# A change to a kernel

A Trainium2 kernel in Tile. Each change is traced through the code before it is run; then its result is given, and at the end why.

## The inputs

From the reference program:

~~~python
kernel_name = 'mk_seq_preln_d4_jaxref_r8_2dfd1f'
~~~

The reference program's inputs, by name, type and shape:

~~~text
L0_attn_x: float32 [4, 1024, 128]
L0_attn_Wq: float32 [128, 128]
L0_attn_Wk: float32 [128, 128]
L0_attn_Wv: float32 [128, 128]
L0_attn_Wb: float32 [128, 8]
L0_attn_ln_w: float32 [128]
L0_attn_ln_b: float32 [128]
L0_ffn_W1: float32 [128, 512]
L0_ffn_b1: float32 [512]
L0_ffn_quantum_phases: float32 [512]
L0_ffn_quantum_weights_real: float32 [512]
L0_ffn_quantum_weights_imag: float32 [512]
L0_ffn_W2: float32 [512, 128]
L0_ffn_b2: float32 [128]
L1_attn_W_Q: float32 [128, 128]
L1_attn_W_KV: float32 [128, 256]
L1_attn_W1: float32 [128, 128]
L1_attn_b1: float32 [128]
L1_attn_W2: float32 [128, 128]
L1_attn_b2: float32 [128]
L1_ffn_gate_w: float32 [128, 8]
L1_ffn_gate_b: float32 [8]
L1_ffn_expert_w: float32 [8, 128, 128]
L1_ffn_expert_b: float32 [8, 128]
L2_attn_Wq: float32 [128, 128]
L2_attn_bq: float32 [128]
L2_attn_Wk: float32 [128, 128]
L2_attn_bk: float32 [128]
L2_attn_Wv: float32 [128, 1024]
L2_attn_bv: float32 [1024]
L2_attn_gamma: float32 [128]
L2_attn_beta: float32 [128]
L2_ffn_W_r: float32 [128, 128]
L2_ffn_W_k: float32 [128, 128]
L2_ffn_W_v: float32 [128, 128]
L2_ffn_mu_r: float32 [128]
L2_ffn_mu_k: float32 [128]
L3_attn_q_w: float32 [128, 128]
L3_attn_k_w: float32 [128, 128]
L3_attn_v_w: float32 [128, 128]
L3_attn_out_w: float32 [128, 128]
L3_attn_out_b: float32 [128]
L3_ffn_w_gate: float32 [8, 128]
L3_ffn_w1: float32 [8, 128, 64]
L3_ffn_w2: float32 [8, 64, 128]
L3_ffn_w3: float32 [8, 128, 64]
L3_ffn_sw1: float32 [128, 128]
L3_ffn_sw2: float32 [128, 128]
L3_ffn_sw3: float32 [128, 128]
L3_ffn_expert_bias: float32 [8]
~~~

## The kernel

This version passes the check below. Parts that the changes do not touch are left out, as marked.

~~~python
import math
from contextlib import ExitStack
import concourse.bass as bass
import concourse.tile as tile
from concourse import mybir
from concourse._compat import with_exitstack
from concourse.masks import make_identity
F32 = mybir.dt.float32
AF = mybir.ActivationFunctionType
ALU = mybir.AluOpType
AX = mybir.AxisListType
PSUM = bass.MemoryType.PSUM
P = 128
NB, SEQ, D = 4, 1024, 128
TPB = SEQ // P
# ... lines 16 to 20 left out
class Net:
# ... lines 22 to 57 left out
    def tok(self, t, n=P):
# ... lines 59 to 72 left out
    def layernorm(self, twice=None):
        tc = self.tc
        with tc.tile_pool(name="ln", bufs=2) as pool, tc.tile_pool(name="ln_ps", bufs=4, space=PSUM) as ps:
# ... lines 76 to 81 left out
    def ln_moments(self, pool, b, twice=None):
# ... lines 83 to 85 left out
        s, q = self.ahead.pop(b)
# ... lines 87 to 101 left out
    def ln_roots(self, pool, bs):
# ... lines 103 to 106 left out
        for b in bs:
            del self.ahead[b]
        rs, nm = (pool.tile([P, len(bs), TPB], F32, tag=f"{t}{len(bs)}", name=t) for t in ("rs", "nm"))
        own = slice(bs[0], bs[-1] + 1)
        nc.scalar.activation(rs, self.sums[:, 1, own, :], AF.Sqrt, bias=self.eps, scale=1.0 / D)
        nc.vector.reciprocal(rs, rs)
        nc.vector.scalar_tensor_tensor(nm, self.sums[:, 0, own, :], -0.5, rs, ALU.mult, ALU.mult)
# ... lines 114 to 141 left out
    def ln_scale(self, pool, ps, b, by, twice=None):
# ... lines 143 to 145 left out
        for n in range(TPB // 4):
# ... lines 147 to 149 left out
            dst = self.tok(b * TPB + 4 * n, 512)
# ... lines 151 to 163 left out
    def l0_attn_load(self):
        nc = self.nc
        w = self.const.tile([P, 264], F32, tag="wkvb", name="wkvb")
# ... lines 167 to 170 left out
    def l0_attn(self):
        nc, tc = self.nc, self.tc
        wkvb, wq, ln_w, ln_b = self.l0
        H, HD, C = 8, 16, 32
        NS, LAG = SEQ // C, 15
        PARTS = (1, 4, 8, 12, 16, 20, 24, 28, 31)
        mm = nc.tensor.matmul
        tok = self.xnT.rearrange("p (c r) -> p c r", r=P)
        with ExitStack() as c_:
# ... lines 180 to 182 left out
            ld = dram.tile([NS, NB, H, C, C], F32, tag="ld", name="ld")
            td = dram.tile([NS, NB, H, C, C], F32, tag="td", name="td")
# ... lines 185 to 197 left out
            vk = one.tile([P, NS, H, 2 * HD], F32, tag="vk", name="vk")
            beta = one.tile([P, NS, H], F32, tag="beta", name="beta")
            rn = one.tile([P, NS, H], F32, tag="rn", name="rn")
            kns = ring(LAG + 2, [P, H, C], "kn")
# ... lines 202 to 205 left out
            pick = one.tile([P, 4, HD], F32, tag="pick", name="pick")
            bb = one.tile([P, NB], F32, tag="bb", name="bb")
            nbb = one.tile([P, NB], F32, tag="nbb", name="nbb")
            upper = one.tile([P, P], F32, tag="upper", name="upper")
            above = one.tile([P, C, C], F32, tag="above", name="above")
            clear(ups + kns)
            nc.gpsimd.memset(above, -1.0)
            nc.gpsimd.affine_select(
                out=above, in_=above, compare_op=ALU.is_gt, fill=0.0, base=0,
                pattern=[[-1, C], [1, C]], channel_multiplier=0,
            )
            def masks():
                nc.gpsimd.memset(bb, 1.0)
                band(bb, NB, 0, C, 0)
                nc.gpsimd.tensor_scalar_mul(nbb, bb, -1.0)
                nc.gpsimd.memset(upper, 1.0)
                band(upper.rearrange("p (b i) -> p b i", b=NB), NB, 0, C, C)
                nc.gpsimd.affine_select(
                    out=upper, in_=upper, compare_op=ALU.is_ge, fill=0.0, base=0,
                    pattern=[[1, P]], channel_multiplier=-1,
                )
            quarter = self.ident.rearrange("p (j v) -> p j v", j=4)
            nc.gpsimd.tensor_copy(pick, quarter[:, :, 0:HD])
            clear(Ss)
            for S in Ss:
                nc.gpsimd.tensor_scalar_mul(
                    S.rearrange("p g b (j v) -> p (g b) j v", j=4),
                    quarter[:, :, HD:].unsqueeze(1).to_broadcast([P, 2 * NB, 4, HD]), -1.0,
                )
            nc.gpsimd.memset(vk[:, 0:4, :, HD:], 0.0)
            clear(tbs)
            nc.gpsimd.memset(wqp, 0.0)
            nc.gpsimd.tensor_copy(wqp[:, :, 0:HD], wq.rearrange("p (h d) -> p h d", h=H))
            def heads(a):
                return a.rearrange("p (h d) -> p h d", h=H)
            def spread(a):
                return a.unsqueeze(2).to_broadcast([P, H, HD])
            psc = c_.enter_context(tc.tile_pool(name="dns", bufs=1, space=PSUM))
            ptp = c_.enter_context(tc.tile_pool(name="dnt", bufs=1, space=PSUM))
            psp = c_.enter_context(tc.tile_pool(name="dnu", bufs=1, space=PSUM))
            psm = c_.enter_context(tc.tile_pool(name="dnm", bufs=2, space=PSUM))
            sp = psp.tile([P, 2, NB, 64], F32, tag="sp", name="sp")
            z = ups[0].rearrange("p a b -> p (a b)")
            def no_state():
                for g in range(2):
                    mm(
                        sp[:, g].rearrange("p a b -> p (a b)"), lhsT=z[:, 0:P], rhs=z, start=g == 0, stop=True,
                        skip_group_check=True,
                    )
            kT, qs, Ls, Ts, late = {}, {}, {}, {}, {}
            wide = psc.tile([P, 4, 512], F32, tag="sc", name="wide")
            srs, snm, s_, q_ = (two.tile([P, NB, TPB], F32, tag=f"n{i}", name=f"n{i}", bufs=1) for i in range(4))
            def combine(lo, hi):
                own = slice(lo, hi)
                self.ln_combine(two, self.st0[:, :, own, :], s_[:, :, own], q_[:, :, own])
                rs = srs[:, :, own]
# ... lines 262 to 268 stand in the diff
                xns[i] = xn = two.tile([P, NB, D], F32, tag="xn", name="xn")
                for b in range(NB):
                    rows = self.x[:, b * TPB + i, :]
                    sl, bl = srs[:, b, i : i + 1], snm[:, b, i : i + 1]
                    if i < 2:
                        nc.scalar.activation(xn[:, b, :], rows, AF.Identity, bias=bl, scale=sl)
                    else:
                        nc.gpsimd.tensor_scalar(xn[:, b, :], rows, sl, bl, ALU.mult, ALU.add)
            def turn(i):
                xn = xns.pop(i)
                for b in range(NB):
                    nc.tensor.transpose(xp[:, b, :], xn[:, b, :], self.ident)
                nc.scalar.copy(
                    tok[:, 4 * i : 4 * i + 4].rearrange("p c (b t) -> p b c t", b=NB),
# ... lines 283 to 316 stand in the diff
                own = rn[:, lo:hi, :]
                nc.scalar.activation(own, own, AF.Sqrt)
                nc.vector.tensor_scalar_max(own, own, 1e-12)
                nc.vector.reciprocal(own, own)
            def score(w, r, use):
                sc = wide[:, :, 2 * P * use : 2 * P * use + 2 * P]
                for g in range(2):
                    for j in range(4):
                        hr = slice(32 * j, 32 * j + 32)
                        mm(sc[:, j, g * P : g * P + P], lhsT=w[hr, g, :], rhs=r[hr, g, :], start=True, stop=True)
                return sc.rearrange("p j (g t) -> p j g t", g=2)
            def flip(c):
                kn = kns[c % len(kns)]
                nc.gpsimd.tensor_mul(kn[:, :, 0:HD], vk[:, c, :, 0:HD], spread(rn[:, c, :]))
                nc.gpsimd.tensor_mul(vk[:, c, :, 0:HD], kn[:, :, 0:HD], spread(beta[:, c, :]))
                tp = ptp.tile([P, 2, 2, P], F32, tag="tp", name="tp")
                for i, t in enumerate((kn, vk[:, c])):
                    for g in range(2):
                        nc.tensor.transpose(
                            tp[:, i, g, :], t[:, 4 * g : 4 * g + 4, :].rearrange("p a b -> p (a b)"), self.ident
                        )
                yield
                kt = two.tile([P, 2, P], F32, tag="kt", name="kt", bufs=LAG + 1)
                nc.scalar.copy(kt, tp[:, 0])
                bt = two.tile([P, 2, P], F32, tag="bt", name="bt", bufs=3)
                nc.scalar.copy(bt, tp[:, 1])
                kT[c] = (kt, bt)
            def gram(c):
                kt, bt = kT[c]
                sc = score(kt, bt, 0)
                yield
                kk = two.tile([P, H, P], F32, tag="kk", name="kk")
                nc.scalar.copy(kk.rearrange("p (j g) t -> p j g t", g=2), sc)
                for b in range(NB):
                    r = slice(C * b, C * b + C)
                    nc.sync.dma_start(ld[c, b].rearrange("h s t -> s h t"), kk[r, :, r])
                if c % 4 == 3:
                    Ls[c // 4] = L = two.tile([P, C, C], F32, tag="L", name="L", bufs=3)
                    nc.sync.dma_start(L, ld[c - 3 : c + 1].rearrange("c b h s t -> (c b h) s t"))
            def solve(n, part):
# ... lines 357 to 359 left out
                T, L = Ts[n], Ls[n]
# ... lines 361 to 370 left out
                if part == 7:
                    nc.vector.memset(T.rearrange("p a b -> p (a b)")[:, 0 : C * C : C + 1], 1.0)
                    nc.sync.dma_start(td[4 * n : 4 * n + 4].rearrange("c b h s t -> (c b h) s t"), T)
                    del Ls[n]
            def by_turns(runs):
                while runs:
                    runs = [r for r in runs if next(r, self) is not self]
                    yield
            def fetch(c):
                tb = tbs[c % len(tbs)]
                for b in range(NB):
                    r = slice(C * b, C * b + C)
                    nc.sync.dma_start(tb[r, :, r], td[c, b].rearrange("h s t -> s h t"))
            def query(n, g):
                if g == 0:
                    qs[n] = two.tile([P, 4, 2, P], F32, tag="qp", name="qp")
                pq = ptp.tile([P, 2, 2, P], F32, tag="tp", name="pq").rearrange("p a b c -> p (a b c)")
                mm(
                    pq, lhsT=wqp[:, 4 * g : 4 * g + 4, :].rearrange("p a b -> p (a b)"),
                    rhs=tok[:, 4 * n : 4 * n + 4], start=True, stop=True,
                )
                nc.scalar.copy(qs[n][:, :, g, :], pq.rearrange("p (c t) -> p c t", c=4))
            def apply(c):
                tb = tbs[c % len(tbs)]
                wp = psm.tile([P, 2, P], F32, tag="sm", name="wp")
                for g in range(2):
                    for j in range(4):
                        mm(
                            wp[32 * j : 32 * j + 32, g, :], lhsT=vk[:, c, 4 * g + j, :], rhs=tb[:, 2 * j + g, :],
# ... lines 400 to 402 left out
            def with_state(out, w, g, start=True):
                for b in range(NB):
                    r = slice(C * b, C * b + C)
                    mm(out[r, g, :], lhsT=w[:, g, r], rhs=Ss[c % 2][:, g, b, :], start=start, stop=True, skip_group_check=not start)
            def attend(c):
                sc = score(kT[c][0], qs[c // 4][:, c % 4], 1)
                mt = two.tile([P, H, P], F32, tag="mt", name="mt")
                nc.vector.tensor_mul(
                    mt.rearrange("p (j g) t -> p j g t", g=2), sc,
                    upper.unsqueeze(1).unsqueeze(2).to_broadcast([P, 4, 2, P]),
                )
                del kT[c]
                return mt
# ... lines 416 to 434 left out
            def norm(n):
                o, mv, rs = outs.pop(n)
# ... lines 437 to 445 left out
            def every(k):
                n = (slot - k) // 4
                return (n,) if (slot - k) % 4 == 0 and 0 <= n < NS // 4 else ()
            parts = {}
            for n in range(NS // 4):
                for i in range(8):
                    when = 4 * n - 10 + i
                    if n == 0:
                        when = -10 + i // 2
                    elif n == 1:
                        when = -6 + i
                    parts.setdefault(when, {}).setdefault(n, []).append(i)
            def several(n, own):
                for i in own:
                    yield from solve(n, i)
            for b in range(NB):
                for i in range(TPB):
                    nc.vector.bn_stats(self.st0[:, b, i, :], self.x[:, b * TPB + i, :])
                    if (b, i) == (NB - 1, 0):
                        combine(0, 1)
                        normalize(0)
                        turn(0)
                        project(0)
            combine(1, TPB)
            take_keys(0)
# ... lines 471 to 478 stand in the diff
                    next(first[c][k], None)
# ... lines 480 to 495 stand in the diff
            values(0)
            go(2, 1)
            normalize(2)
# ... lines 499 to 515 stand in the diff
                if 0 <= c + 2 < NS:
                    fetch(c + 2)
                for _ in cut:
                    pass
                if run:
                    mt = late.pop(c)
                    up = psm.tile([P, 2, 64], F32, tag="sm", name="up")
                    for g in range(2):
                        with_state(up, wus.pop(c) if g else wus[c], g)
                if 0 <= c + LAG + 1 < NS:
                    ahead.append(flip(c + LAG + 1))
                if 4 <= c + LAG < NS:
# ... lines 528 to 539 stand in the diff
                    ux = two.tile([P, 2, NB, 64], F32, tag="ux", name="ux")
                    for b in range(NB):
                        nc.scalar.mul(ux[:, :, b, :], up, nbb[:, b : b + 1])
                for step in ahead[0:1]:
                    next(step, None)
                if run:
                    u = ups[c % 2]
# ... lines 547 to 564 stand in the diff
                    for g in range(2):
                        mm(
                            sp[:, g].rearrange("p a b -> p (a b)"),
                            lhsT=kns[c % len(kns)][:, 4 * g : 4 * g + 4, :].rearrange("p a b -> p (a b)"),
                            rhs=ux[:, g].rearrange("p a b -> p (a b)"), start=False, stop=True, skip_group_check=True,
                        )
                    if c + 1 < NS:
                        for j in range(4):
                            r, d = slice(32 * j, 32 * j + HD), slice(HD * j, HD * j + HD)
                            nc.scalar.copy(Ss[(c + 1) % 2][r, :, :, d], sp[r, :, :, d])
                new = apply(c + 1) if 0 <= c + 1 < NS else None
                if run:
                    oT = psm.tile([P, 2, P], F32, tag="sm", name="oT")
                    for g in range(2):
                        for j in range(4):
                            mm(
                                oT[32 * j : 32 * j + 32, g, :], lhsT=u[:, 4 * g + j, :], rhs=mt[:, 2 * j + g, :],
                                start=True, stop=True,
                            )
                    ot = two.tile([P, 2, P], F32, tag="ot", name="ot")
                    nc.scalar.copy(ot, oT)
                if new is not None:
                    wus[c + 1] = wu = two.tile([P, 2, P], F32, tag="wu", name="wu")
                    nc.scalar.copy(wu, new)
                if 0 <= c + 2 < NS:
                    late[c + 2] = attend(c + 2)
                for g in range(2):
                    for i in every(g - 4):
                        query(i, g)
                if run:
                    op = psm.tile([P, 2, 64], F32, tag="sm", name="op")
                    for g in range(2):
                        with_state(op, qs[c // 4][:, c % 4], g, g == 0)
                    for g in range(2):
                        mm(
# ... lines 600 to 605 left out
                if 0 <= slot < TPB:
                    nc.gpsimd.tensor_add(of(slot), of(slot), ln_b.unsqueeze(1).to_broadcast([P, NB, D]))
                if slot in reloads:
                    reload(reloads.index(slot))
                if slot - 1 in reloads:
                    moments(reloads.index(slot - 1))
                if slot - 2 in reloads:
                    norm(reloads.index(slot - 2))
                if slot - 3 in reloads:
                    next_moments(reloads.index(slot - 3))
    def l0_ffn_load(self):
        W2 = self.w["L0_ffn_W2"]
        self.f0 = dict(
# ... lines 619 to 629 left out
    def l0_ffn(self, behind):
# ... lines 631 to 634 left out
        with ExitStack() as c_:
            ln = c_.enter_context(tc.tile_pool(name="f0l", bufs=2))
            few = c_.enter_context(tc.tile_pool(name="f0m", bufs=4))
            lps = c_.enter_context(tc.tile_pool(name="f0q", bufs=2, space=PSUM))
# ... lines 639 to 657 left out
            def chunk(n):
                act = two.tile([P, NF, 512], F32, tag="act", name="act")
                for c in range(NF):
                    hp = ph.tile([P, 512], F32, tag="hp", name="hp")
                    nc.tensor.matmul(
                        hp, lhsT=f["W1"][:, c * P : (c + 1) * P], rhs=self.tok(4 * n, 512), start=True, stop=True
# ... lines 664 to 711 left out
    def l1_attn(self):
# ... lines 713 to 716 left out
        with ExitStack() as c_:
# ... lines 718 to 722 left out
            def project(bs, few, ln, lps, ps):
                by = self.ln_roots(few, bs)
                if bs[0] == 0:
                    self.l1_mask(ln, mask)
                for b, m in zip(bs, by):
                    self.ln_scale(ln, lps, b, m)
                    for s in range(0, SEQ, 512):
                        for dst, cols in ((kT, slice(0, 128)), (vT, slice(128, 256))):
                            pp = ps.tile([P, 512], F32, tag="pp" if ps.name == "f0k" else "hp", name="pp")
                            nc.tensor.matmul(
                                pp, lhsT=wkv[:, cols], rhs=self.tok(b * TPB + s // P, 512), start=True, stop=True
                            )
                            at = dst[:, s // CH : (s + 512) // CH, b, :]
                            px = pp.rearrange("p (c t) -> p c t", t=CH)
                            if dst is kT:
                                nc.vector.tensor_copy(at, px)
                            else:
                                nc.scalar.copy(at, px)
            self.l0_ffn(project)
# ... lines 742 to 745 left out
        with tc.tile_pool(name="l1o", bufs=2) as two, tc.tile_pool(name="l1q", bufs=2, space=PSUM) as ps:
# ... lines 747 to 754 left out
            b2p = ps.tile([1, D], F32, tag="two", name="b2p", bufs=1)
# ... lines 756 to 758 left out
            bp = ps.tile([P, D], F32, tag="two", name="bp", bufs=1)
            nc.tensor.matmul(bp, lhsT=self.ones[0:1, :], rhs=b2r, start=True, stop=True)
            b2 = two.tile([P, D], F32, tag="b2", name="b2", bufs=1)
            nc.vector.tensor_copy(b2, bp)
            for n in range(NB * SEQ // 512):
                hp = ps.tile([P, 512], F32, tag="hp", name="hp")
                nc.tensor.matmul(hp, lhsT=qw, rhs=self.tok(4 * n, 512), start=True, stop=True)
# ... lines 766 to 783 left out
    def l1_rounds(self, keep, kT, vT, mask):
# ... lines 785 to 791 left out
        mm = nc.tensor.matmul
        bad = keep.tile([1, 1], mybir.dt.int32, tag="bad", name="bad")
        with ExitStack() as c_:
# ... lines 795 to 812 left out
            class Chunk:
# ... lines 814 to 821 left out
                def gram(self):
                    self.gp = sq(pgr, "gr")
                    mm(self.gp, lhsT=self.k, rhs=self.k, start=True, stop=True)
# ... lines 825 to 832 left out
                def h_corr(self, first):
                    if first:
                        self.hp = sq(php, "hp")
                    mm(self.hp, lhsT=self.dh, rhs=self.gam, start=first, stop=not first)
                def h_main(self, start, stop):
                    if start:
                        self.hp = sq(php, "hp")
                    mm(self.hp, lhsT=W1, rhs=self.k, start=start, stop=stop)
# ... lines 841 to 845 left out
                def dy_gram(self):
                    ep = sq(pgr, "gr")
                    mm(ep, lhsT=self.dy, rhs=self.dy, start=True, stop=True)
                    self.dlt = sq(two, "dlt")
                    nc.vector.tensor_mul(self.dlt, ep, mask)
                def y_corr(self):
                    self.yp = sq(pyp, "yp")
                    mm(self.yp, lhsT=self.dr, rhs=self.lam, start=True, stop=False)
                def y_main(self, start=False):
                    if start:
                        self.yp = sq(pgr, "gr")
                    mm(self.yp, lhsT=W2, rhs=self.a, start=start, stop=True)
# ... lines 858 to 873 left out
                def a_gram(self):
                    self.lp = sq(pgr, "gr")
                    mm(self.lp, lhsT=self.a, rhs=self.a, start=True, stop=True)
# ... lines 877 to 879 left out
                def dp_corr(self):
                    self.dp = sq(pyp, "dp")
                    mm(self.dp, lhsT=self.dlt, rhs=self.last_ar[:, 0:P], start=True, stop=False)
                def dp_main(self, start=False):
                    if start:
                        self.dp = sq(pgr, "gr")
                    mm(self.dp, lhsT=self.dy, rhs=W2T, start=start, stop=True)
# ... lines 887 to 905 left out
            q.gram()
# ... lines 907 to 921 left out
            for c in range(NC):
# ... lines 923 to 962 left out
                ahead("gram")
                ahead("gamma")
                u1 = sq(pyp, "dp")
                mm(u1, lhsT=q.kr, rhs=q.dh, start=True, stop=True)
# ... lines 967 to 971 left out
                mm(u2, lhsT=q.ar[:, 0:P], rhs=q.dr, start=True, stop=True)
                ahead("h_main", True, False)
                ub = ptr.tile([P, 2], F32, tag="tr", name="ub")
                mm(ub, lhsT=q.dh, rhs=both, start=True, stop=True)
# ... lines 976 to 981 left out
                mm(u3, lhsT=q.dr, rhs=q.ar, start=True, stop=True)
# ... lines 983 to 987 left out
            mm(tp, lhsT=self.ones[:, 0:1], rhs=most.rearrange("p c i q -> p (c i q)"), start=True, stop=True)
# ... lines 989 to 1002 left out
    def l1_steps(self, kT, vT):
# ... lines 1004 to 1007 left out
        with tc.tile_pool(name="stc", bufs=1) as one, tc.tile_pool(name="st", bufs=2) as two, tc.tile_pool(
# ... lines 1009 to 1020 left out
    def l1_step(self, ps, sb, k, v):
# ... lines 1022 to 1032 left out
        nc.scalar.activation(s, hp, AF.Sigmoid, bias=B1)
# ... lines 1034 to 1045 left out
        for i, t in enumerate((a, g, dy, k)):
# ... lines 1047 to 1071 left out
    def gates(self, pool, psum, w, bias, t0=0, n=NT):
        nc, E = self.nc, 8
        gp = psum.tile([P, n, E], F32, tag="gp", name="gp", bufs=1)
        for t in range(n):
            nc.tensor.matmul(gp[:, t, :], lhsT=self.tok(t0 + t), rhs=w, start=True, stop=True)
# ... lines 1077 to 1090 left out
    def l1_ffn(self):
# ... lines 1092 to 1094 left out
        with ExitStack() as c:
            ln = c.enter_context(tc.tile_pool(name="f1l", bufs=2))
            lps = c.enter_context(tc.tile_pool(name="f1q", bufs=2, space=PSUM))
# ... lines 1098 to 1103 left out
            ps = c.enter_context(tc.tile_pool(name="f1p", bufs=2, space=PSUM))
            def weights(b):
# ... lines 1106 to 1109 left out
                sm = one.tile([P, TPB], F32, tag="sm", name="sm")
                nc.vector.tensor_reduce(sm, g, axis=AX.X, op=ALU.add)
                z = one.tile([P, TPB], F32, tag="z", name="z")
                nc.vector.tensor_scalar(z, sm, 0.0, None, ALU.is_equal)
                nc.vector.tensor_add(sm, sm, z)
                nc.vector.reciprocal(sm, sm)
                nc.vector.tensor_mul(g, g, sm.unsqueeze(2).to_broadcast([P, TPB, E]))
                return g
            def biases(b, g):
# ... lines 1119 to 1122 left out
                for n in range(TPB // 4):
                    bp = ps.tile([P, 4, D], F32, tag="bp", name="bp", bufs=1)
                    nc.tensor.matmul(
                        bp.rearrange("p a b -> p (a b)"), lhsT=gT,
                        rhs=eb[:, 4 * n : 4 * n + 4, :].rearrange("p a b -> p (a b)"), start=True, stop=True,
                    )
                    self.add_four(b * TPB + 4 * n, bp)
            def tile_of(t, g):
                xs = self.x[:, t, :]
                eps = []
                for h in range(2):
                    ep = ps.tile([P, 4, D], F32, tag="ep", name="ep", bufs=3)
                    nc.tensor.matmul(
                        ep.rearrange("p a b -> p (a b)"), lhsT=self.tok(t),
# ... lines 1137 to 1157 left out
    def padded(self, pool, tag, src, H, HD):
# ... lines 1159 to 1161 left out
        nc.gpsimd.tensor_copy(t[:, :, 0:HD], src.rearrange("p (h d) -> p h d", h=H))
        return t
    def attentions(self):
# ... lines 1165 to 1168 left out
        LAG = 11
# ... lines 1170 to 1172 left out
        class Layer:
            def __init__(self, H, HD, scale, first, ws):
                self.H, self.HD, self.scale, self.first = H, HD, scale, first
# ... lines 1176 to 1178 left out
        with ExitStack() as c:
# ... lines 1180 to 1183 left out
            sm = c.enter_context(tc.tile_pool(name="ats", bufs=4, space=PSUM))
# ... lines 1185 to 1188 left out
            vp = sm.tile([P, P], F32, tag="sm", name="vp")
            nc.tensor.matmul(vp, lhsT=self.ones[0:1, :], rhs=row, start=True, stop=True)
            vrow = one.tile([P, P], F32, tag="vrow", name="vrow")
            nc.vector.tensor_copy(vrow, vp)
# ... lines 1193 to 1196 left out
            ends = M * TURNS + LAG + 1
# ... lines 1198 to 1201 left out
            cp = sm.tile([P, 1], F32, tag="sm", name="cp")
# ... lines 1203 to 1228 left out
            state = [dict(q=qring[m % 3], k=kring[m % 3]) for m in range(M)]
            batch = [dict() for _ in range(2 * NB)]
            for m, st in enumerate(state):
                L = st["L"] = two_ if m < three.first else three
# ... lines 1233 to 1237 left out
            def pair(name):
                return [pap.tile([P, 512], F32, tag="pa", name=name) for _ in range(2)]
# ... lines 1240 to 1251 left out
            def value(n):
                ba = batch[n]
                L, b = ba["L"], ba["b"]
                pv = products("pv", lambda i: self.tok(b * TPB + i), L.wv)
                cut = TPB // 2 * L.H
                v = [vring[n % 2][:, i * cut : i * cut + cut, 0 : L.HD] for i in range(2)]
                pv = [p.rearrange("p (i d) -> p i d", d=L.HD) for p in pv]
# ... lines 1259 to 1262 left out
                row = vrow.rearrange("p (h d) -> p h d", h=L.H).unsqueeze(1).to_broadcast([P, 4, L.H, L.HD])
# ... lines 1264 to 1270 left out
            def project(n, name):
                ba = batch[n]
                L, b = ba["L"], ba["b"]
                w_, col_ = (L.wk, L.kcol) if name == "k" else (L.wq, L.qcol)
                ba[name] = t = wide(name)
                pp = pair("pp")
                for i in range(2):
                    nc.tensor.matmul(pp[i], lhsT=w_, rhs=self.tok(b * TPB + 4 * i, 512), start=True, stop=True)
                lo, hi = halves(t)
                if col_ is None:
                    nc.scalar.copy(lo, pp[0])
                    nc.vector.tensor_copy(hi, pp[1])
                else:
                    nc.scalar.activation(lo, pp[0], AF.Identity, bias=col_)
                    if n < 2:
                        nc.scalar.activation(hi, pp[1], AF.Identity, bias=col_)
                    else:
                        nc.vector.tensor_scalar_add(hi, pp[1], col_)
            def spread(m, name):
                st = state[m]
                t, src, L = st[name], st["ba"][name], st["L"]
                for j in range(4):
                    h = 4 * st["g"] + j
                    nc.sync.dma_start(t[32 * j : 32 * j + L.HD, :], src[h * L.HD : (h + 1) * L.HD, :])
                if name == "q" and m >= 3:
# ... lines 1296 to 1299 left out
                    if three.first <= m < three.first + 3:
                        for j in range(4):
                            nc.sync.dma_start(
                                t[32 * j + L.HD : 32 * j + ONE, :].rearrange("p (a b) -> p a b", a=4),
# ... lines 1304 to 1342 left out
            def scan(m, turn, hp):
                st = state[m]
                i, n = turn // 2, turn % 2
                bm = maxima(m)
                pa = pair("pa")
                def score(j):
                    r = slice(32 * j, 32 * j + 32)
# ... lines 1350 to 1364 left out
            def scan_alone(m, turn):
                st = state[m]
                i, n = turn // 2, turn % 2
                bm = maxima(m)
                banks = [bank() for _ in range(4)] if n else pair("pa") + pair("pa")
                for j in range(4):
                    r = slice(32 * j, 32 * j + 32)
# ... lines 1372 to 1377 left out
            def weigh(m, turn, js, banks):
                st = state[m]
                n, kc = turn // TPB, turn % TPB
                es = st.setdefault("es", {})
                if turn not in es:
                    es[turn] = two.tile([P, 4, 512], F32, tag="es", name="es", bufs=3)
                for j, pb in zip(js, banks):
                    r = slice(32 * j, 32 * j + 32)
# ... lines 1386 to 1389 left out
                def exps():
                    for j, pb in zip(js, banks):
                        nc.scalar.activation(es[turn][:, j, :], pb, AF.Exp, scale=st["L"].scale)
                return exps
            def bank(name="pb"):
                return sm.tile([P, 512], F32, tag="sm", name=name)
            def gather(m, turn, alone):
                st = state[m]
                g, H = st["g"], st["L"].H
                n, kc = turn // TPB, turn % TPB
                if turn == 0:
                    st["oT"] = two.tile([P, SEQ], F32, tag="oT", name="oT")
                es, po = st["es"].pop(turn), bank("po")
# ... lines 1403 to 1407 left out
                own = st["oT"][:, n * 512 : (n + 1) * 512]
                if alone:
                    if kc == 0:
                        nc.vector.tensor_copy(own, po)
                    else:
                        nc.vector.tensor_add(own, po, own)
                elif kc == 0:
                    nc.scalar.copy(own, po)
                else:
                    part = two.tile([P, 512], F32, tag="part", name="part", bufs=3)
                    nc.scalar.copy(part, po)
                    nc.gpsimd.tensor_add(own, own, part)
            jobs = {}
            def at(turn, rnd, what, *args):
                jobs.setdefault((turn, rnd), []).append((what, args))
            def collect(m):
# ... lines 1424 to 1427 left out
                for j in range(4):
                    h = 4 * g + j
                    nc.sync.dma_start(ba["o"][h * L.HD : (h + 1) * L.HD, :], st["oT"][32 * j : 32 * j + L.HD, :])
                    nc.sync.dma_start(ba["s"][h : h + 1, :], st["oT"][32 * j + ONE : 32 * j + ONE + 1, :])
            def heads(n):
                ba = batch[n]
                b, H, HD = ba["b"], 8, 16
# ... lines 1435 to 1444 left out
                def turn():
                    ov = o.rearrange("p (s r) -> p r s", r=8)
                    tp = turned("tp2", lambda r: ov[:, r, :])
                    ob = wide("w0").rearrange("p (h r d) -> p h r d", h=H, r=8)
                    for i in range(2):
                        own = slice(4 * i, 4 * i + 4)
                        nc.vector.tensor_mul(
                            ob.rearrange("p h r d -> p r h d")[:, own], tp[i].rearrange("p (r h d) -> p r h d", r=4, h=H),
                            rec[:, own].unsqueeze(3).to_broadcast([P, 4, H, HD]),
                        )
                    nc.gpsimd.tensor_add(xs, xs, ob.rearrange("p h r d -> p h (r d)"))
                return weights, turn
            def mixed_heads(n):
                ba = batch[n]
                b, H, HD = ba["b"], 16, 8
# ... lines 1460 to 1464 left out
                four = [slice(0, 4), slice(4, 8)]
                def weights():
# ... lines 1467 to 1469 left out
                    for i, s in enumerate(four):
# ... lines 1471 to 1473 left out
                def turn():
                    tp = turned("tp2", lambda i: o[:, i * P : i * P + P])
                    for i, s in enumerate(four):
                        nc.vector.tensor_mul(
                            att[:, s].rearrange("p i (h d) -> p i h d", h=H), tp[i].rearrange("p (i h d) -> p i h d", i=4, h=H),
                            rec[:, s].unsqueeze(3).to_broadcast([P, 4, H, HD]),
                        )
# ... lines 1481 to 1484 left out
                def out():
                    pr = products("pr", lambda i: oo[:, i, :], a3["wo"])
                    for i, s in enumerate(four):
                        nc.vector.tensor_add(xs[:, s], pr[i].rearrange("p (i d) -> p i d", i=4), xs[:, s])
                return weights, turn, back, out
# ... lines 1490 to 1527 left out
            def flip(b, key):
                tp = turned("lt", lambda i: key["xn"][:, i, :])
                nc.scalar.copy(self.tok(b * TPB, 512), tp[0])
                nc.vector.tensor_copy(self.tok(b * TPB + 4, 512), tp[1])
            def shift(b, key, step, half):
                gp = nc.gpsimd
                xb = self.tok(b * TPB, SEQ)
# ... lines 1535 to 1539 left out
                own, prev, full = slice(at_, hi), slice(at_ - 1, hi - 1), slice(lo, hi)
                if step == 0:
                    gp.tensor_sub(k[:, own], xb[:, own], xb[:, prev])
# ... lines 1543 to 1546 left out
                elif step == 2:
                    gp.tensor_add(r[:, own], r[:, own], xb[:, prev])
                elif step == 3:
                    gp.tensor_scalar(k[:, full], k[:, full], mk, None, ALU.mult)
                else:
                    gp.tensor_add(k[:, own], k[:, own], xb[:, prev])
            def receptance(key):
                rp = products("rp", lambda i: key["mr"][:, i * P : i * P + P], wr)
                key["r"] = wide("w3")
                for r, p in zip(halves(key["r"]), rp):
# ... lines 1557 to 1565 left out
            def squares(key, half):
                s = slice(512 * half, 512 * half + 512)
                nc.gpsimd.tensor_mul(key["ka"][:, s], key["ka"][:, s], key["ka"][:, s])
            def values(key):
                vp = products("vp", lambda i: key["ka"][:, i * P : i * P + P], wh)
                for r, p in zip(halves(key["r"]), vp):
                    nc.vector.scalar_tensor_tensor(r, r, 1.0, p, ALU.add, ALU.mult)
# ... lines 1573 to 1577 left out
            def finish(n):
                for i, step in enumerate((heads if n < NB else mixed_heads)(n)):
                    at(batch[n]["last"] + LAG + 21 + 2 * i, 1, step)
            for n in range(2 * NB):
                L, t = batch[n]["L"], batch[n]["first"] * TURNS
                batch[n]["last"] = u = t + (L.G - 1) * TURNS
                if 0 < n < 2 * NB - 1:
                    at(u + 4, 1, project, n + 1, "k")
                    at(u + 7, 1, project, n + 1, "q")
                if n != 1:
                    at(t + 4, 1, value, n)
                at(u + LAG + TURNS + 2, 1, finish, n)
                if n < NB:
                    f, b, key = u + LAG + 23, n, [{}, {}]
# ... lines 1592 to 1597 left out
                    at(f + 12, 1, flip, b, key[0])
# ... lines 1599 to 1602 left out
                    at(f + 26, 1, squares, key[1], 0)
                    at(f + 26, 1, squares, key[1], 1)
                    at(f + 28, 1, values, key[1])
# ... lines 1606 to 1613 left out
                    at(f + 38, 1, flip, b, key[0])
            for m in range(M):
# ... lines 1616 to 1625 left out
                at(t + LAG + TURNS + 1, 1, collect, m)
            for i in range(2):
                at((three.first - 2 + 2 * i) * TURNS + LAG + 5, 1, sums_last, i)
            ready(0)
            for name in ("k", "q"):
                project(0, name)
                spread(0, name)
            for i, (what, args) in enumerate(((project, (1, "k")), (project, (1, "q")), (value, (1,)))):
                at(6 + i, 1, what, *args)
            for i, (what, args) in enumerate(((ready_v, (0,)), (ready_m, ()), (ready, (1,)), (ready, (2,)), (ready_v, (1,)))):
# ... lines 1636 to 1645 left out
            def flipped(b):
                tp = turned("lt", lambda i: normed[b][:, i, :])
                nc.scalar.copy(self.tok(b * TPB, 512), tp[0])
                nc.vector.tensor_copy(self.tok(b * TPB + 4, 512), tp[1])
# ... lines 1650 to 1654 left out
            def do(t, rnd):
                for what, args in jobs.pop((t, rnd), ()):
                    what(*args)
            t = 0
            while t < ends or jobs:
                w = t - LAG
# ... lines 1661 to 1681 left out
    def l2_attn_load(self):
        self.a2 = dict(
            wq=self.mat("L2_attn_Wq"), wk=self.mat("L2_attn_Wk"), wv=self.mat("L2_attn_Wv"),
            gamma=self.col("L2_attn_gamma"), beta=self.col("L2_attn_beta"),
# ... lines 1686 to 1692 left out
    def l3_attn_load(self):
        self.a3 = dict(
# ... lines 1695 to 1697 left out
    def l3_ffn_load(self):
# ... lines 1699 to 1702 left out
        self.f3 = dict(
            gate=self.mat("L3_ffn_w_gateT"), w13=w13,
# ... lines 1705 to 1708 left out
    def ranks(self, pool, s, n):
# ... lines 1710 to 1712 left out
        for i in range(n):
            for r, op in ((slice(0, i), ALU.is_ge), (slice(i + 1, n), ALU.is_gt)):
# ... lines 1715 to 1720 left out
    def l3_ffn(self):
        nc, tc, f = self.nc, self.tc, self.f3
        E, HID = 8, 64
        self.layernorm()
        with ExitStack() as c:
            one = c.enter_context(tc.tile_pool(name="f3c", bufs=1))
            two = c.enter_context(tc.tile_pool(name="f3", bufs=2))
            ps = c.enter_context(tc.tile_pool(name="f3p", bufs=2, space=PSUM))
            def shared(n):
                gp = ps.tile([P, 512], F32, tag="pa", name="gp_")
                nc.tensor.matmul(gp, lhsT=f["s1"], rhs=self.tok(4 * n, 512), start=True, stop=True)
                up = ps.tile([P, 512], F32, tag="pb", name="up")
                nc.tensor.matmul(up, lhsT=f["s3"], rhs=self.tok(4 * n, 512), start=True, stop=True)
# ... lines 1734 to 1745 left out
            score = self.gates(one, ps, f["gate"], None)
# ... lines 1747 to 1809 left out
            for q in range(NT * 2 // 4):
# ... lines 1811 to 1829 left out
                sg = two.tile([P, 4, HID], F32, tag="sg", name="sg")
                nc.scalar.activation(sg, ri[:, :, 0:HID], AF.Silu)
                nc.gpsimd.tensor_mul(sg, sg, ri[:, :, HID:])
                for i in range(4):
                    n = 4 * q + i
                    nc.tensor.matmul(
                        ph, lhsT=z[:, n, :, :].rearrange("p a b -> p (a b)"), rhs=sg[:, i, :],
# ... lines 1837 to 1850 left out
    def run(self):
# ... lines 1852 to 1860 left out
        self.layernorm(twice=(self.a2["gamma"], self.a2["beta"]))
# ... lines 1862 to 1864 left out
        for sl in (slice(TPB, 2 * TPB), slice(2 * TPB, 3 * TPB), slice(3 * TPB, 4 * TPB), slice(1, TPB), slice(0, 1)):
# ... lines 1866 to 1869 left out
def kernel(**inputs):
# ... lines 1871 to 1873 left out
    laid = dict(inputs)
# ... lines 1875 to 1884 left out
    for name, a in laid.items():
# ... lines 1886 to 1895 left out
~~~

## The check

Each version is built for the chip and then run in the instruction-level simulator with its race detector on. The run must end, and the outputs must be finite and agree with the reference within bounds. A version can fail by a data race, a semaphore race, a deadlock, NaN or inf, wrong values, a read of memory that it has not written, or a refusal by the build. The simulator fills memory that was never written with NaN and refuses most reads of bytes that still belong to an earlier tile. Tile gives a tile its slot at its first write; tiles of one tag take their slots in the order in which the code first writes them, while other ready work may be reordered; a deadlock over slots is found when the kernel is built.

## Change 1, to the kernel above

~~~diff
--- before.py
+++ after.py
@@ -262,7 +262,7 @@
                 nc.scalar.activation(rs, q_[:, :, own], AF.Sqrt, bias=self.eps, scale=1.0 / D)
                 nc.vector.reciprocal(rs, rs)
                 nc.vector.scalar_tensor_tensor(snm[:, :, own], s_[:, :, own], -0.5, rs, ALU.mult, ALU.mult)
-            xns, sgs, vs, sqs = {}, {}, {}, {}
+            xns, sgs, vs, sqs, vbs = {}, {}, {}, {}, {}
             xp = sp.rearrange("p a b c -> p (a b c)").rearrange("p (b t) -> p b t", b=NB)
             beside = wide[:, :, 2 * P :]
             def normalize(i):
@@ -283,34 +283,33 @@
                     xp.rearrange("p b (c t) -> p b c t", c=4),
                 )
             def project(i):
-                bp = psm.tile([P, 4, H], F32, tag="sm", name="bp")
+                vbs[i] = [psm.tile([P, 2, 136], F32, tag="sm", name="vp") for _ in range(2)]
                 for j in range(4):
-                    mm(beside[:, j, :], lhsT=tok[:, 4 * i + j], rhs=wkvb[:, 0:256], start=True, stop=True)
-                    mm(bp[:, j, :], lhsT=tok[:, 4 * i + j], rhs=wkvb[:, 256:264], start=True, stop=True)
-                sgs[i] = bp
+                    mm(beside[:, j, 0:P], lhsT=tok[:, 4 * i + j], rhs=wkvb[:, 0:P], start=True, stop=True)
+                    mm(vbs[i][j // 2][:, j % 2, :], lhsT=tok[:, 4 * i + j], rhs=wkvb[:, P:], start=True, stop=True)
             def take_keys(i):
                 c4 = slice(4 * i, 4 * i + 4)
                 nc.scalar.copy(vk[:, c4, :, 0:HD], beside[:, :, 0:P].rearrange("p c (h d) -> p c h d", h=H))
                 sqs[i] = sq = two.tile([P, 4, H, HD], F32, tag="on", name="sq", bufs=3)
                 nc.gpsimd.tensor_mul(sq, vk[:, c4, :, 0:HD], vk[:, c4, :, 0:HD])
+            def gate(i):
+                sgs[i] = sg = two.tile([P, 1024], F32, tag="mt", name="sg")[:, 0 : 4 * 136].rearrange("p (c d) -> p c d", c=4)
+                for k, vp in enumerate(vbs[i]):
+                    nc.scalar.activation(sg[:, 2 * k : 2 * k + 2, :], vp, AF.Sigmoid)
             def strengths(i):
-                nc.scalar.activation(beta[:, 4 * i : 4 * i + 4, :], sgs.pop(i), AF.Sigmoid)
-            def gate(i):
-                sg = two.tile([P, 1024], F32, tag="mt", name="sg")[:, 0 : 4 * P].rearrange("p (c d) -> p c d", c=4)
-                nc.scalar.activation(sg, beside[:, :, P:], AF.Sigmoid)
+                nc.vector.tensor_copy(beta[:, 4 * i : 4 * i + 4, :], sgs[i][:, :, P:])
+            def gated(i):
                 vs[i] = v = two.tile([P, 4, D], F32, tag="on", name="v", bufs=3)
-                nc.vector.tensor_mul(v, beside[:, :, P:], sg)
+                for k, vp in enumerate(vbs.pop(i)):
+                    own = slice(2 * k, 2 * k + 2)
+                    nc.vector.tensor_mul(v[:, own, :], vp[:, :, 0:P], sgs[i][:, own, 0:P])
+                del sgs[i]
             def values(i):
                 c4 = slice(4 * i, 4 * i + 4)
                 nc.gpsimd.tensor_mul(
                     vk[:, c4, :, HD:], vs.pop(i).rearrange("p c (h d) -> p c h d", h=H),
                     beta[:, c4, :].unsqueeze(3).to_broadcast([P, 4, H, HD]),
                 )
-            def take(i):
-                take_keys(i)
-                gate(i)
-                strengths(i)
-                values(i)
             def squares(i):
                 nc.vector.tensor_reduce(rn[:, 4 * i : 4 * i + 4, :], sqs.pop(i), axis=AX.X, op=ALU.add)
             def inverse_norms(lo, hi):
@@ -471,8 +470,10 @@
             normalize(1)
             squares(0)
             inverse_norms(0, 4)
+            gate(0)
             strengths(0)
             turn(1)
+            gated(0)
             first = [(flip(c), gram(c)) for c in range(4)]
             def go(c, k, end=False):
                 if end:
@@ -480,16 +481,13 @@
                 else:
                     next(first[c][k])
             go(0, 0)
-            gate(0)
             go(0, 0, True)
             go(1, 0)
             go(0, 1)
-            project(1)
             go(1, 0, True)
             go(0, 1, True)
             go(2, 0)
             go(1, 1)
-            take(1)
             go(2, 0, True)
             go(1, 1, True)
             go(3, 0)
@@ -499,17 +497,60 @@
             go(3, 0, True)
             go(2, 1, True)
             go(3, 1)
+            project(1)
+            go(3, 1, True)
+            take_keys(1)
+            squares(1)
+            inverse_norms(4, 8)
+            gate(1)
+            strengths(1)
+            gated(1)
             turn(2)
-            squares(1)
-            go(3, 1, True)
-            inverse_norms(4, 8)
-            pieces = dict(zip((-12, -11, -9, -7, -5, -3), range(2, TPB)))
+            takes = dict(zip((-12, -11, -9, -7, -6, -4), range(2, TPB)))
+            projects = {k - 1: i for k, i in takes.items()}
+            masks_at, norms = -10, {-10: (8, 16), -3: (16, NS)}
+            for slot in range(3 - LAG, -2):
+                c = slot
+                cut = by_turns([several(n, parts[slot][n]) for n in sorted(parts.get(slot, ()))])
+                for _ in cut:
+                    pass
+                if slot - 1 in takes:
+                    squares(takes[slot - 1])
+                if slot in norms:
+                    inverse_norms(*norms[slot])
+                f, g = flip(c + LAG + 1), gram(c + LAG) if c + LAG > 3 else None
+                if g:
+                    next(g)
+                next(f)
+                if g:
+                    next(g, None)
+                next(f, None)
+                if slot == 3 - LAG:
+                    values(1)
+                    project(2)
+                    normalize(3)
+                if slot - 1 in takes:
+                    values(takes[slot - 1])
+                if slot in takes:
+                    own = takes[slot]
+                    take_keys(own)
+                    gate(own)
+                    strengths(own)
+                    gated(own)
+                if slot in projects and slot > 2 - LAG:
+                    turn(projects[slot])
+                    project(projects[slot])
+                    if projects[slot] + 1 < TPB:
+                        normalize(projects[slot] + 1)
+                if slot == masks_at:
+                    masks()
+                for g in range(2):
+                    for i in every(g - 4):
+                        query(i, g)
             reloads = [NS - TPB - 1 + i for i in range(TPB - 1)] + [NS]
-            for slot in range(3 - LAG, NS + 4):
+            no_state()
+            for slot in range(-2, NS + 4):
                 c = slot
-                own = pieces.get(slot)
-                if slot == -2:
-                    no_state()
                 cut = by_turns([several(n, parts[slot][n]) for n in sorted(parts.get(slot, ()))])
                 run = 0 <= c < NS
                 ahead = []
@@ -528,12 +569,6 @@
                     ahead.append(gram(c + LAG))
                 for step in ahead[0:1]:
                     next(step)
-                if slot == -12:
-                    normalize(3)
-                if slot == -10:
-                    masks()
-                if own:
-                    project(own)
                 for step in ahead[1:]:
                     next(step)
                 if run:
@@ -547,18 +582,6 @@
                     nc.scalar.mul(u[:, :, 0:HD], heads(up.rearrange("p g d -> p (g d)")), -1.0)
                 for step in ahead[1:]:
                     next(step, None)
-                if own:
-                    take(own)
-                if slot - 1 in pieces:
-                    squares(pieces[slot - 1])
-                    if pieces[slot - 1] == 3:
-                        inverse_norms(8, 16)
-                    if pieces[slot - 1] == TPB - 1:
-                        inverse_norms(16, NS)
-                if slot + 1 in pieces:
-                    turn(pieces[slot + 1])
-                if slot + 2 in pieces and pieces[slot + 2] > 3:
-                    normalize(pieces[slot + 2])
                 if slot - 2 in reloads:
                     root(reloads.index(slot - 2))
                 if run:
~~~

### Trace

1. The diff, hunk by hunk.
 - Hunk 1: adds the dict `vbs`.
 - Hunk 2: `project` now fills two `psm` tiles `[P, 2, 136]`, tag "sm", and only `beside[:, j, 0:P]` of `wide`. `gate` makes one sigmoid tile, tag "mt". `strengths` copies beta from it. The new `gated` makes `v`, tag "on". `take` goes, and with it the fixed order take_keys, gate, strengths, values.
 - Hunk 3: `gate(0)` and `gated(0)` are placed around `strengths(0)` and `turn(1)`.
 - Hunk 4: the early `gate(0)`, `project(1)` and `take(1)` are removed.
 - Hunk 5: `project(1)` to `gated(1)` come after `go(3, 1)`. A new loop covers slots -12 to -3, and `no_state()` moves in front of the main loop, which starts at -2.
 - Hunks 6 and 7: the matching blocks leave the main loop.

2. Shapes in `project`. `wkvb` is `[P, 264]`, so `wkvb[:, P:]` has 136 columns, equal to the last dim of `vp`. One `vp` is 2 x 136 x 4 = 1088 bytes, inside one 2 KiB bank. Two start=True matmuls share that bank on disjoint columns. By the Trainium skill's PSUM page, `first_mm` clears bits and not data, and neither group accumulates further, so the first product survives. `beside[:, j, 0:P]` sits at columns 256 to 383 of bank j.

3. Do two "sm" tiles per project starve the pool (`psm` bufs=2)? Both slots are taken by `vbs[i]` until `gated(i)`.
 - The sequence is project(0), gated(0), project(1), gated(1), then in slot -12 project(2), gated(2), project(3).
 - Slot -11 has gated(3). Projects 4, 5, 6 and 7 fall in slots -10, -8, -7 and -5; their gated calls in -9, -7, -6 and -4.
 - In slot -7 gated(5) stands above project(6).
 - The other "sm" users are `wp` (first in slot -1), `up`, `oT` and `op` (slot 0 on), all after gated(7). The slots always come free.

4. Does `sg`, tag "mt", meet `attend`'s `mt`? The first `attend` is in slot -2 for chunk 0. The last `sg` is read in slot -4. `attend` also writes columns 256 to 511 of `wide`, where `beside` lies, and the last `take_keys` is in slot -4 too. No overlap in program order, and Tile orders the accesses.

5. Operands. `gate` is ScalarE reading PSUM and writing SBUF. `gated` is VectorE with one PSUM tensor (`vp`) and one SBUF tensor (`sgs[i]`), within the one-PSUM-input rule. `strengths` is an SBUF copy. `values` on GpSimd stays in SBUF. All legal.

6. "on", bufs=3: at slot -12 `values(1)` consumes v(1), then sq(2) and v(2) are written. In slot -11 `squares(2)` and `values(2)` come before sq(3) and v(3). At most three are live.

7. Is `rn` ready for each flip? Slot -10 runs `squares(3)` and then `inverse_norms(8, 16)`; `squares(2)` ran in -11. Flip of chunk 8 is in slot -8. Slot -3 runs `squares(7)` before `inverse_norms(16, NS)`, and flip 16 is in slot 0. For chunks 4 to 7, `squares(1)` and `inverse_norms(4, 8)` precede the loop. Each rn range is whole.

8. The removed `take(1)` also ran `values(1)`. Where is it now? The block after `go(3, 1)` has project, take_keys, squares, inverse_norms, gate, strengths, gated and turn(2), with no `values(1)`. The only call left is in the loop under `if slot == 3 - LAG:`.

9. First trip by hand: LAG = 15, slot = -12, c = -12.
 - `parts` has no key -12; its lowest is -10. `slot - 1` is -13, not in `takes`. -12 is not in `norms`.
 - `f` is `flip(c + LAG + 1)`, which is flip(4). `gram(c + LAG)` would be gram(3), so `g` is None.
 - `next(f)` runs flip(4) up to its yield, then `next(f, None)` finishes it.
 - Only afterwards comes `values(1)`.

10. What does flip(4) read? It writes `vk[:, 4, :, 0:HD]`, then for `t` = `vk[:, 4]` it transposes `t[:, 4 * g : 4 * g + 4, :]`. `vk` is `[P, NS, H, 2 * HD]`, so the slice takes all 32 columns of each head, the HD: half included.

11. Who wrote `vk[:, 4, :, HD:]` before that? The printed writers are:
 - `nc.gpsimd.memset(vk[:, 0:4, :, HD:], 0.0)`, chunks 0 to 3 only;
 - `values(0)`, chunks 0 to 3;
 - `take_keys`, columns 0:HD only;
 - `flip`, columns 0:HD only.
 That memset is what lets flips 0 to 3 run before `values(0)`. Nothing does the same for chunk 4. In the earlier version `take(1)` ran `values(1)` before any flip of chunk 4. `vk` is allocated just above in a hidden-line pool, but no writer of these bytes can stand before its `tile()` line, and the lines from there to flip's first use are printed, except 202 to 205, which sit among allocations.

12. Could scheduling rescue it? The transpose is traced before the multiply in `values(1)`, so Tile records a write after a read and keeps the transpose first. The bytes are unwritten on every schedule.

13. Consequence if the read were let through: `bt` of chunk 4 carries NaN in its v rows. `score(kt, bt, 0)` contracts 32 rows per head, the v rows among them. The zeros that `clear(kns)` leaves in `kn` do not cancel NaN, so `kk`, `L` and the solve for chunks 4 to 7 would be NaN. The root is still the read.

14. Remaining flips: flip(5) in slot -11 follows `values(1)`. Flip(8) in -8 follows `values(2)` in -11. Flip(12) in -4 follows `values(3)` in -10. Flip(16) in 0 follows `values(4)` in -8. Only chunk 4 is early.

15. `no_state()` before slot -2 comes after `turn(7)` in slot -5, so `sp`, shared with `xp`, is no longer read for transposes. `masks()` in slot -10 precedes the first use of `upper`. `query(0, 0)` and `query(0, 1)` fall in slots -4 and -3, once each.

16. Weighing: banks, slots, tags and norms close. One fault is certain on every schedule: in slot -12 flip(4) transposes the v half of `vk[:, 4]` before `values(1)` writes it. The forecast is a read of memory never written, with NaN on the way as the nearest alternative label.

Verdict before the run: it reads memory that it has not written, or goes out of bounds (chance of passing: 3 in 100).

### Result

The version produced NaN or inf.

~~~text
NonfiniteError: tp_416 has 16384 nan elements, 50%
~~~

## Trying a fix

Steps 8 to 11 found this fault. `tp_416` is flip(4)'s `tp`: 16 unwritten v rows in each of 4 heads give 64 partitions, times 256 columns, or 16384 NaN: half of `tp[:, 1]`, copied to `bt`. `values(1)` must precede flip(4); right after `gated(1)` its inputs exist.

~~~diff
--- before.py
+++ after.py
@@ -506,4 +506,5 @@
             strengths(1)
             gated(1)
+            values(1)
             turn(2)
             takes = dict(zip((-12, -11, -9, -7, -6, -4), range(2, TPB)))
@@ -527,5 +528,4 @@
                 next(f, None)
                 if slot == 3 - LAG:
-                    values(1)
                     project(2)
                     normalize(3)
~~~

`strengths(1)` and `gated(1)` supply beta and `vs[1]`, so `values(1)` fills the v half of chunks 4 to 7 before flip(4) is traced. It runs once, as its loop call goes. No tile is added, and v(1) in tag "on" has its last use earlier. Later flips already follow their values. The risk left is a second fault that the NaN hid, in the reordered projections or in left-out lines; it looks small. Chance of passing: 88 in 100.

The patched version passed the check.

The pass confirms that `values(1)` before flip(4) removes the NaN, and the check finds no second fault behind it; the patched version was not run on a chip. The patch cures the fault. It gives up only the change's flip(4) ahead of that multiply. The try's "`values(1)` must precede flip(4)" is too strict: flip(4) needs only finite bytes there, because in `score` they meet zeros of `kt`, so a memset of the v half of `vk[:, 4]` before flip(4) would serve too. Flips 0 to 3 have the memset, and the flips from 5 on already follow their values, so no other printed place needs mending.

## Why change 1 failed

The deciding rule, that memory never written holds NaN, belongs to the checker. Before the change, the call of `take(1)` ahead of flip(4) protected chunks 4 to 7, as the memset protects chunks 0 to 3. A chip would read leftover bytes instead; in `score` these v rows meet zeros of `kt`, which is harmless if the bytes are finite and harmful if they are NaN or inf (not run).

The trace in hindsight. Steps 8 to 12 found the true cause; the stop was reported as NaN in `tp`, which step 16 held only as "the nearest alternative label". The result shows that the read of the unwritten half goes through; by the count, it is caught at the copy out of `tp`.

Step 13 is false in "`kk`, `L` and the solve for chunks 4 to 7 would be NaN": `kk` is per chunk, so only chunk 4's is hit, and `L` is laid out `(c b h)`, so only 32 of its 128 partitions are loaded from it. The solve's lines are partly left out.

Step 11 is false in "printed, except 202 to 205": lines 357 to 359, 361 to 370, 400 to 402, 416 to 434 and 437 to 445 are left out too and stand before the first call of `flip`. That none of these lines, nor 202 to 205, fills the columns before flip(4) is a guess that both the NaN and the patched version's pass agree with.

To carry over. When a change moves the call that fills part of a tile behind a reader of the whole tile, either put the fill back in front of that reader or, where that part only meets zeros in what follows, as here in `score`, check that an initial memset covers every chunk read before the fill, here chunk 4 and not only chunks 0 to 3.
